# A change to a kernel

A Trainium2 kernel in Tile. Each change is traced through the code before it is run; then its result is given, and at the end why.

## The inputs

From the reference program:

~~~python
kernel_name = 'mk_metaformer_d2_conv_nhwc96_6f033f'
~~~

The reference program's inputs, by name, type and shape:

~~~text
x: float32 [1, 64, 64, 96]
L0_conv_in_proj_w: float32 [96, 384]
L0_conv_conv_w: float32 [192, 1, 3, 3]
L0_conv_conv_b: float32 [192]
L0_conv_x_proj_w: float32 [192, 38]
L0_conv_dt_proj_w: float32 [6, 192]
L0_conv_dt_proj_b: float32 [192]
L0_conv_A_log: float32 [192, 16]
L0_conv_D_skip: float32 [192]
L0_conv_out_proj_w: float32 [192, 96]
L0_conv_ln_g: float32 [192]
L0_conv_ln_b: float32 [192]
L0_ffn_W1: float32 [384, 96]
L0_ffn_b1: float32 [384]
L0_ffn_W2: float32 [96, 384]
L0_ffn_b2: float32 [96]
L1_conv_W_in: float32 [384, 96]
L1_conv_conv_w: float32 [192, 192, 3, 3]
L1_conv_conv_b: float32 [192]
L1_conv_x_proj_w: float32 [38, 192]
L1_conv_dt_proj_w: float32 [192, 6]
L1_conv_dt_proj_b: float32 [192]
L1_conv_A_logs: float32 [192, 16]
L1_conv_Ds: float32 [192]
L1_conv_W_out: float32 [96, 192]
L1_ffn_W1: float32 [384, 96]
L1_ffn_b1: float32 [384]
L1_ffn_W2: float32 [96, 384]
L1_ffn_b2: float32 [96]
~~~

## The kernel

This version passes the check below. Parts that the changes do not touch are left out, as marked.

~~~python
import math
from contextlib import ExitStack
import concourse.bass as bass
import concourse.tile as tile
from concourse import mybir
from concourse.masks import make_identity
from concourse._compat import with_exitstack
F32 = mybir.dt.float32
F16 = mybir.dt.float16
BF16 = mybir.dt.bfloat16
FP8 = mybir.dt.float8e5
I32 = mybir.dt.int32
# ... lines 13 to 15 left out
PSUM = bass.MemoryType.PSUM
DRAM = bass.MemoryType.DRAM
P = 128
HW = 64
L = HW * HW
NJ = L // P
CD = 96
DI = 192
# ... lines 24 to 26 left out
CH = 512
NCH = L // CH
ROWS = CH // HW
# ... lines 30 to 32 left out
NS = 4
SC = L // NS
XB, XC, XW = 32, 64, 80
EPS = 1e-12
DEAD = 104.5
TE = 160
BUCKETS = ((0, 1, 160), (1, 2, 80), (2, 4, 52), (4, 8, 32), (8, 16, 18))
TS = sum((n1 - n0) * t for n0, n1, t in BUCKETS)
TW = -(-TE // HW) * HW
LOG1P = (2.00000001, 0.66666322, 0.40024595, 0.27965158, 0.28157778)
def grid(ap):
    return ap.rearrange("p (a b) -> p a b", b=HW)
def cols(ap):
    return ap.rearrange("p (h w) -> p w h", w=HW)
def view(ap, order):
    return grid(ap) if order == 0 else cols(ap)
LANES = (slice(0, 64), slice(64, 128))
def place(c):
    return c % 4 // 2, c // 4 * 2 + c % 2
def chunk(c):
    return slice(c * CH, (c + 1) * CH)
def split_columns(ap):
    return ap.rearrange("p (b r w) -> p w b r", b=2, w=HW)
def by_half(ap):
    return ap.rearrange("p (w b h r) -> h p w b r", b=2, h=2, r=16)
class Net:
    def __init__(self, ctx, tc, x, out):
# ... lines 60 to 65 left out
        self.res = rp.tile([P, NCH, 4, CD], F32, tag="res", name="res")
        xv = x.rearrange("(c p j) d -> p c j d", c=NCH, j=4)
        for c in range(NCH):
# ... lines 69 to 75 left out
        self.one = self.column("one", 1.0)
# ... lines 77 to 80 left out
        self.low = self.column("low", 0.0)
    def column(self, name, value):
        if not hasattr(self, "columns"):
            self.columns = iter(self.cp.tile([P, 8], F32, tag="columns", name="columns").rearrange("p (n o) -> n p o", o=1))
# ... lines 85 to 89 left out
    def norm_chunk(self, pool, c, eps, dtype, name):
# ... lines 91 to 103 left out
        nc.scalar.activation(v, v, AF.Sqrt, bias=eps, scale=1.0 / CD)
# ... lines 105 to 108 left out
    def to_channels(self, t, xn, ident, to, order="c (p j) -> c j p", keep=lambda instruction: None):
# ... lines 110 to 114 left out
    def layer0(self, w, w1):
        nc, tc = self.nc, self.tc
        with ExitStack() as ctx:
            wp = ctx.enter_context(tc.tile_pool(name="mw0", bufs=1))
            yp = ctx.enter_context(tc.tile_pool(name="my0", bufs=1))
# ... lines 120 to 126 stand in the diff
            self.u_d = [self.scratch(f"u0{g}", [GP[g], L]) for g in range(2)]
            self.front0(wp, w, w1, pad)
            with tc.If(self.alive > 0):
                self.scan_all()
            self.open1(w1)
            self.back0()
    def weights0(self, wp, w):
        nc = self.nc
        def load(name, src, queue=nc.sync):
            t = wp.tile(list(src.shape), F32, tag=name, name=f"{name}0")
            queue.dma_start(t, src)
            return t
        def twice(name, src):
            t = wp.tile([P, src.shape[1]], F32, tag=name, name=f"{name}0")
            for r in LANES:
                nc.sync.dma_start(t[r], src[P:DI, :])
            return t
        def const(name, n):
            return wp.tile([P, n], F32, tag=name, name=name)
        self.w_in = load("w_in", w["w_in"], nc.scalar)
        self.cw = [load(f"cw{g}", w["conv_w"][g * P : (g + 1) * P, :], nc.scalar) for g in range(2)]
# ... lines 148 to 153 stand in the diff
                nc.sync.dma_start(self.na16[1][LANES[h], 8 * q : 8 * q + 8], w["a_log1"][LANES[q], :])
        self.a_log = [load(f"alog{g}", w[f"a_log{g}"]) for g in range(2)]
        w_out = [load("wo0", w["w_out"][0:P, :]), twice("wo1", w["w_out"])]
        self.wg, self.wb = [], []
        for to, name, at in ((self.wg, "wg", 3), (self.wb, "wb", 4)):
            for g in range(2):
                t = const(f"{name}{g}", CD)
                nc.gpsimd.tensor_scalar(t, w_out[g], self.vec[g][:, at : at + 1], None, ALU.mult)
                to.append(t)
# ... lines 163 to 166 left out
        for g in range(2):
            t = const(f"d4{g}", 1)
            nc.gpsimd.tensor_scalar(t, self.vec[g][:, 2:3], 4.0, None, ALU.mult)
            self.d4.append(t)
        self.dup = const("dup", P)
        for r in LANES:
            nc.vector.tensor_tensor(self.dup[:, r], self.ident[:, 0:64], self.ident[:, 64:128], ALU.add)
# ... lines 174 to 176 left out
        for i, t in enumerate(self.rows):
            nc.gpsimd.memset(t, 0.0)
            for k in range(2):
                if i == 2:
                    nc.gpsimd.memset(t[LANES[k], k : k + 1], 1.0 / DI)
                elif i == k:
# ... lines 183 to 189 stand in the diff
                    t,
                    self.dup[:, 0:64].unsqueeze(1).to_broadcast([P, 9, 64]),
                    self.cw[g].unsqueeze(2).to_broadcast([P, 9, 64]),
                    ALU.mult,
                )
            )
            self.diag.append(t)
    def prepare0(self):
        nc, keep = self.nc, self.keep
        for t in self.na16:
            keep(nc.scalar.activation(t, t, AF.Exp))
        keep(nc.scalar.activation(self.low, self.low, AF.Silu))
    def padded(self, li, pool):
        nc = self.nc
        pad = [pool.tile([P, HW + 2, HW + 2], F32, tag=f"pad{g}", name=f"pad{li}{g}") for g in range(2)]
        for t in pad:
# ... lines 206 to 211 stand in the diff
            t = ps.tile([P, CH], F32, tag=tag, name=f"in{name}{g}")
            keep(nc.tensor.matmul(t, self.w_in[:, g * P : (g + 1) * P], xt, start=True, stop=True))
            dst = pad[g][:, 1 + c * ROWS : 1 + (c + 1) * ROWS, 1 : HW + 1]
            (nc.scalar.copy if g == 0 else nc.vector.tensor_copy)(dst, grid(t))
    def front0(self, wp, w, w1, pad):
        nc, tc = self.nc, self.tc
        with ExitStack() as ctx:
            fp = ctx.enter_context(tc.tile_pool(name="f0", bufs=1))
            lp = ctx.enter_context(tc.tile_pool(name="ln0", bufs=2))
            ep = ctx.enter_context(tc.tile_pool(name="ends", bufs=1))
            pm = ctx.enter_context(tc.tile_pool(name="ps_m0", bufs=6, space=PSUM))
            pe = ctx.enter_context(tc.tile_pool(name="ps_e0", bufs=2, space=PSUM))
            xt = fp.tile([CD, L], F32, tag="xt", name="xt0")
            self.norm_in0(wp, lp, pm, pe, xt, pad)
# ... lines 226 to 235 stand in the diff
        def small(name, c):
            return lp.tile([P, 4], F32, tag=name, name=f"{name}a{c}")
        def wide(name, c):
            return lp.tile([P, 4, CD], F32, tag=name, name=f"{name}a{c}")
        def spread(t):
            return t.unsqueeze(2).to_broadcast([P, 4, CD])
        keep(nc.scalar.activation(small("lnr", "x")[:, 0:1], self.eps6, AF.Sqrt))
        warm = pe.tile([P, CH], F32, tag="e", name="warm")
        for i in range(20):
            keep(nc.tensor.matmul(warm[:, 0:P], self.ident, self.ident, start=True, stop=True))
        for i in range(NCH + 2):
            new, mid, old = (c if 0 <= c < NCH else None for c in (i, i - 1, i - 2))
# ... lines 248 to 255 stand in the diff
                keep(nc.scalar.activation(v[mid], v[mid], AF.Sqrt, bias=self.eps6, scale=1.0 / CD))
            if new is not None:
                m, x = small("lnm", new), self.res[:, new]
                keep(nc.vector.tensor_reduce(m, x, AX.X, ALU.add))
                xc[new] = wide("lnxc", new)
                keep(nc.vector.scalar_tensor_tensor(xc[new], spread(m), -1.0 / CD, x, ALU.mult, ALU.add))
                v[new] = wide("lnsq", new)
                keep(nc.scalar.activation(v[new], xc[new], AF.Square))
            if mid is not None:
                r, xn = small("lnr", mid), wide("lnxn", mid)
                keep(nc.vector.reciprocal(r, v.pop(mid)))
                keep(nc.vector.tensor_tensor(xn, xc.pop(mid), spread(r), ALU.mult, saturate=False))
                tr = pe.tile([P, CH], F32, tag="e", name=f"tr0{mid}")
                t4 = tr.rearrange("c (p j) -> c j p", j=4)
# ... lines 270 to 278 stand in the diff
                self.diagonals(wp)
    def image(self, pad, g, rows, c, tap):
        dy, dx = divmod(tap, 3)
        return pad[g][rows, c * ROWS + dy : c * ROWS + dy + ROWS, dx : dx + HW]
# ... lines 283 to 383 stand in the diff
        h, s = place(c)
        r = LANES[h]
        for j in range(4):
            at = [slice(k * CH + j, (k + 1) * CH, 4) for k in (c, s)]
            keep(nc.tensor.matmul(t[:, j, :], y[0][:, at[0]], w[0], start=True, stop=False))
            keep(nc.tensor.matmul(t[:, j, :], y[1][r, at[1]], w[1][r], start=False, stop=True))
    def scan_ends(self, ep, pm, ps, pad, beside):
        nc, keep = self.nc, self.keep
        beside = iter(beside)
        def others(n):
            for _ in range(n):
                next(beside)()
        def tile6(name, n=TE):
            return ep.tile([P, 6, n], F32, tag=name, name=name)
        keeps = ep.tile([P, TS], F32, tag="keeps", name="keeps")
# ... lines 399 to 404 left out
        least = ep.tile([P, nb + 2], F32, tag="least", name="least")
        for g in range(2):
            keep(
                nc.gpsimd.tensor_scalar(
                    least[:, nb + g : nb + g + 1], self.vec[g][:, 4:5], 0.0, 1e30, ALU.is_equal, ALU.mult
                )
            )
        ue, xe = tile6("ue", TW), ep.tile([XW, 4, TE], F32, tag="xe", name="xe")
        z, dt = tile6("ze"), tile6("dte")
        v, w = tile6("v", TS), tile6("w", TS)
        zz, p = v[:, :, 0:TE], w[:, :, 0:TE]
        def x_proj(d):
            t = ps.tile([P, CH], F32, tag="e", name=f"xe{d}")
            r = LANES[d % 2]
            keep(nc.tensor.matmul(t[0:XW, 0:TE], self.w_x[0], ue[:, d, 0:TE], start=True, stop=False))
            keep(nc.tensor.matmul(t[0:XW, 0:TE], self.w_x[1][r], ue[r, 4 + d // 2, 0:TE], start=False, stop=True))
            keep(nc.vector.tensor_scalar(xe[:, d, :], t[0:XW, 0:TE], self.gain[0:XW], None, ALU.mult))
        def dt_proj(j):
            t = ps.tile([P, 2, TE], F32, tag="e", name=f"de{j}")
            if j < 2:
                keep(nc.tensor.matmul(t, self.w_dt[:, 0:P], xe[0:RANK, 2 * j : 2 * j + 2, :], start=True, stop=True))
            else:
                for w, r in enumerate(LANES):
# ... lines 428 to 432 left out
            bias = self.vec[j // 2][:, 1:2]
            s = slice(2 * j, 2 * j + 2)
            keep(nc.scalar.activation(z[:, s, :], t, AF.Abs, bias=bias))
            keep(nc.scalar.activation(dt[:, s, :], t, AF.Relu, bias=bias))
            keep(nc.scalar.activation(z[:, s, :], z[:, s, :], AF.Sigmoid, bias=self.nln2, scale=-1.0))
            keep(nc.scalar.activation(zz[:, s, :], z[:, s, :], AF.Square))
        def log1p(j):
            s = slice(2 * j, 2 * j + 2)
            self.polynomial(z[:, s, :], zz[:, s, :], dt[:, s, :], p[:, s, :], keep)
        for turn in range(2):
            self.conv_ends(pm, ue, pad, 0, turn)
        self.silu_ends(ue, 0)
        self.conv_ends(pm, ue, pad, 1, 0)
        x_proj(0)
        x_proj(1)
        self.conv_ends(pm, ue, pad, 1, 1)
        self.silu_ends(ue, 1)
        dt_proj(0)
        others(2)
# ... lines 452 to 454 left out
        for i, at in enumerate((XB, XC)):
# ... lines 456 to 466 left out
            for way in range(2):
                nc.sync.dma_start(t[LANES[way], 4:6, :], by_way[way : way + 1].to_broadcast([64, 2, TS]))
            bc.append(t)
        others(1)
# ... lines 471 to 474 left out
        keep(nc.vector.tensor_tensor(ue[:, :, 0:TE], ue[:, :, 0:TE], dt, ALU.mult))
        sums = z
        for s in range(6):
            keep(nc.vector.tensor_tensor_scan(sums[:, s], keeps[:, 0:TE], dt[:, s], 0.0, ALU.mult, ALU.add))
        x = bc[0]
        buckets, o = [], 0
        for n0, n1, k in BUCKETS:
            buckets.append((n0, n1, n1 - n0, k, slice(o, o + (n1 - n0) * k)))
            o = buckets[-1][-1].stop
        for n0, n1, m, k, at in buckets:
            for g, s in ((0, slice(0, 4)), (1, slice(4, 6))):
                q = s.stop - s.start
                keep(
                    nc.vector.tensor_tensor(
                        v[:, s, at].rearrange("p s (n t) -> p s n t", n=m),
                        sums[:, s, 0:k].unsqueeze(2).to_broadcast([P, q, m, k]),
                        self.na16[g][:, n0:n1].unsqueeze(1).unsqueeze(3).to_broadcast([P, q, m, k]),
# ... lines 492 to 498 stand in the diff
                nc.vector.tensor_reduce(
                    least[:, i : i + 1], v[:, :, at.start + k - 1 : at.stop : k], AX.XY, ALU.min
                )
            )
        one = ep.tile([P, 1], F32, tag="least1", name="least1")
        keep(nc.vector.tensor_reduce(one, least, AX.X, ALU.min))
        for n0, n1, m, k, at in buckets:
            xp = x[:, :, at].rearrange("p s (n t) -> p s n t", n=m)
            keep(nc.vector.tensor_tensor(xp, xp, ue[:, :, 0:k].unsqueeze(2).to_broadcast([P, 6, m, k]), ALU.mult))
        keep(nc.scalar.activation(v, v, AF.Exp, scale=-1.0))
        keep(nc.vector.tensor_tensor(x, x, w, ALU.mult))
# ... lines 510 to 516 stand in the diff
            keep(nc.vector.tensor_tensor(x[:, s], x[:, s], v[:, s], ALU.mult))
        for n0, n1, m, k, at in buckets[1:]:
            add = x[:, :, at]
            if m > 1:
                add = sums[:, :, 0:k]
                states = x[:, :, at].rearrange("p s (n t) -> p s t n", n=m)
                keep(nc.vector.tensor_reduce(add, states, AX.X, ALU.add))
            keep(nc.vector.tensor_tensor(x[:, :, 0:k], x[:, :, 0:k], add, ALU.add))
        low = ep.tile([1, 1], F32, tag="low", name="low")
# ... lines 526 to 541 stand in the diff
        for way in range(2):
            add((y0[:, ::-1] if way else y0)[:, 0:TE], x[:, way])
            v = cols(y0)
            v = v[:, ::-1, ::-1] if way else v
            t = x[:, 2 + way]
            add(v[:, 0:whole, :], t[:, 0 : whole * HW].rearrange("p (w h) -> p w h", w=whole))
            add(v[:, whole, 0 : TE % HW], t[:, whole * HW : TE])
        add(y1[LANES[0], 0:TE], x[LANES[0], 4])
        add(y1[LANES[1], ::-1][:, 0:TE], x[LANES[1], 4])
        for way in range(2):
            for h, r in enumerate(LANES):
                v = split_columns(y1[r])
                v = v[:, ::-1, ::-1, ::-1] if way else v
                k = 1 - h if way else h
                t = yc[way][r]
                add(v[:, 0:whole], by_half(t[:, 0 : whole * HW])[k])
                add(v[:, whole, 0, :], t[:, whole * HW + 16 * k : whole * HW + 16 * k + 16])
    def scan_all(self):
        nc, tc = self.nc, self.tc
        with ExitStack() as ctx:
            up = ctx.enter_context(tc.tile_pool(name="ua", bufs=1))
            ps = ctx.enter_context(tc.tile_pool(name="ps_ua", bufs=4, space=PSUM))
            u = [up.tile([P, L], F32, tag=f"u{g}", name=f"ua{g}") for g in range(2)]
            nc.sync.dma_start(u[0], self.u_d[0])
            nc.scalar.activation(self.y[0], u[0], AF.Copy, scale=self.d4[0])
            for r in LANES:
                nc.sync.dma_start(u[1][r], self.u_d[1])
            for c in range(NCH):
                h, s = place(c)
                r = LANES[h]
                nc.scalar.activation(self.y[1][r, chunk(s)], u[1][r, chunk(c)], AF.Copy, scale=self.d4[1][r])
# ... lines 573 to 575 left out
        with tc.tile_pool(name="ps_ob", bufs=2, space=PSUM) as ps:
            for c in range(NCH):
                t = ps.tile([P, 4, CD], F32, tag="ob", name=f"ob{c}")
                self.out_proj(t, self.sz, self.wb, c)
                nc.vector.tensor_tensor(self.res[:, c], self.res[:, c], t, ALU.add)
    def projections(self, li, up, ps, u):
        nc, tc = self.nc, self.tc
        gain = self.gain
        with tc.tile_pool(name=f"pj{li}", bufs=1) as pj, tc.tile_pool(name=f"sp{li}", bufs=2) as sp:
            xd = [pj.tile([XW, L], F32, tag=f"xd{o}", name=f"xd{li}{o}") for o in range(2)]
            for o in range(2):
                for c in range(NCH):
                    t = ps.tile([P, CH], F32, tag="ps", name=f"xd{li}{o}{c}")
                    for g in range(2):
                        nc.tensor.matmul(
                            t[0:XW],
                            self.w_x[g][0 : GP[g]],
                            view(u[g][0 : GP[g], :], o)[:, c * ROWS : (c + 1) * ROWS, :],
# ... lines 594 to 602 left out
            for g in range(2):
                bias = self.vec[g][:, 1:2]
                for q in range(4):
                    z = sp.tile([P, n], F32, tag="z", name=f"z{li}{g}{q}")
                    dt = sp.tile([P, n], F32, tag="dt", name=f"dt{li}{g}{q}")
                    for h in range(n // CH):
# ... lines 609 to 617 left out
                        s = slice(h * CH, (h + 1) * CH)
                        nc.scalar.activation(z[:, s], t, AF.Abs, bias=bias)
                        nc.scalar.activation(dt[:, s], t, AF.Relu, bias=bias)
                    self.softplus(sp, z, dt, n, f"{li}{g}{q}")
                    at = slice(q * n, (q + 1) * n)
# ... lines 623 to 626 left out
    def softplus(self, sp, z, dt, n, name, p=None, keep=(None, None)):
        nc = self.nc
        act, dve = (k or (lambda instruction: None) for k in keep)
        act(nc.scalar.activation(z, z, AF.Sigmoid, bias=self.nln2, scale=-1.0))
        zz = sp.tile([P, n], F32, tag="zz", name=f"zz{name}")
        act(nc.scalar.activation(zz, z, AF.Square))
        if p is None:
# ... lines 634 to 642 left out
    def scan_group(self, g):
        nc, tc = self.nc, self.tc
        with ExitStack() as ctx:
            gp = ctx.enter_context(tc.tile_pool(name=f"sg0{g}", bufs=1))
            st = ctx.enter_context(tc.tile_pool(name=f"st0{g}", bufs=2))
            ps = ctx.enter_context(tc.tile_pool(name=f"ps_y0{g}", bufs=1, space=PSUM))
# ... lines 649 to 654 left out
            s0 = gp.tile([P, L], F32, tag="s0", name=f"s00{g}")
            nc.sync.dma_start(s0, self.dt_d[g])
            s1 = gp.tile([P, L], F32, tag="s1", name=f"s10{g}")
            for o in range(2):
                self.sum_dt(s0, s1, g, o)
                acc = [ps.tile([P, CH], F32, tag=f"acc{c}", name=f"acc0{g}{o}{c}") for c in range(NCH)]
                for k in range(GK[g]):
                    b, cc = self.load_bc(0, st, g, o, k)
                    nc.gpsimd.tensor_tensor(grid(b), grid(b), view(du, o), ALU.mult)
                    hs = self.states_cumsum(st, b, (s0, s1), a[:, k : k + 1], na[:, k : k + 1], f"{g}{o}{k}")
                    nc.vector.tensor_tensor(hs, hs, cc, ALU.mult)
                    for c in range(NCH):
                        nc.tensor.matmul(
                            acc[c],
                            self.ident if g == 0 else self.dup,
                            hs[:, chunk(c)],
# ... lines 671 to 673 left out
                for c in range(NCH):
                    if g == 0:
                        y = view(self.y[0], o)[:, c * ROWS : (c + 1) * ROWS, :]
                        nc.vector.tensor_tensor(y, y, grid(acc[c]), ALU.add)
                    elif o == 0:
                        h, s = place(c)
                        y = self.y[1][LANES[h], chunk(s)]
                        nc.vector.tensor_tensor(y, y, acc[c][LANES[h]], ALU.add)
                    else:
                        for h, r in enumerate(LANES):
                            y = split_columns(self.y[1][r])[:, c * ROWS : (c + 1) * ROWS]
                            nc.vector.tensor_tensor(y, y, by_half(acc[c][r])[h], ALU.add)
    def load_bc(self, li, st, g, o, k):
        nc = self.nc
        tiles = []
        for i, tag in enumerate("bc"):
# ... lines 690 to 696 left out
            tiles.append(t)
        return tiles
    def sum_dt(self, s0, s1, g, o):
        nc = self.nc
        ones = self.one.to_broadcast([P, L])
        if o == 0:
            nc.scalar.copy(s1, s0)
        else:
            nc.sync.dma_start(s0, self.dt_d[g])
            nc.scalar.copy(grid(s1), cols(s0))
        nc.vector.tensor_tensor_scan(s0, ones, s1, 0.0, ALU.mult, ALU.add)
# ... lines 708 to 710 left out
    def states_cumsum(self, st, b, sums, a, na, name):
# ... lines 712 to 714 left out
        for i in range(2):
            h = st.tile([P, L], F32, tag="h", name=f"h{name}{i}")
            nc.scalar.activation(h, sums[i], AF.Sigmoid, bias=self.lneps, scale=na)
            hs.append(h)
        for h in hs:
            nc.vector.tensor_tensor(h, h, b, ALU.mult)
        for i, h in enumerate(hs):
# ... lines 722 to 724 left out
        for i, h in enumerate(hs):
            for q in range(8):
                s = slice(q * n, (q + 1) * n)
                d = st.tile([P, n], F32, tag="d", name=f"d{name}{i}{q}")
                nc.scalar.activation(d, sums[i][:, s], AF.Exp, scale=a)
# ... lines 730 to 732 left out
    def open1(self, w):
# ... lines 734 to 736 left out
        self.pad1 = self.padded(1, kp)
        self.w_in1 = kp.tile([CD, 2 * P], F32, tag="w_in", name="w_in1")
        nc.sync.dma_start(self.w_in1, w["w_in"][:, 0 : 2 * P])
        self.cw1 = [kp.tile([P, 9, DI], F32, tag=f"cw{k}", name=f"cw1{k}") for k in range(2)]
        nc.sync.dma_start(self.cw1[0], w["conv_w"][0:P, :, 0:DI])
        for r in LANES:
            nc.sync.dma_start(self.cw1[1][r], w["conv_w"][P:DI, :, 0:DI])
    def back0(self):
        tc = self.tc
        self.xn_d = self.scratch("xn1", [CD, L])
        with ExitStack() as ctx:
            self.tp = ctx.enter_context(tc.tile_pool(name="af0", bufs=3))
            self.lp = ctx.enter_context(tc.tile_pool(name="al0", bufs=2))
            self.pa = ctx.enter_context(tc.tile_pool(name="ps_a0", bufs=3, space=PSUM))
            self.po = ctx.enter_context(tc.tile_pool(name="ps_o0", bufs=2, space=PSUM))
# ... lines 752 to 758 stand in the diff
                c0 = s // 2 * 4 + s % 2
                return (c0, c0 + 2) if 0 <= s < n else ()
            for s in range(-1, n + 1):
                if s + 1 < n:
# ... lines 763 to 778 left out
    def keep(self, instruction):
        self.tc.keep_in_program_order(instruction)
    def centred(self, s, chunks):
        nc, keep = self.nc, self.keep
        y0, y1 = self.y
        m = [self.pa.tile([P, CH], F32, tag="a", name=f"m{c}") for c in chunks]
        for t, c in zip(m, chunks):
            keep(nc.tensor.matmul(t, self.mean, y0[:, chunk(c)], start=True, stop=False))
        for t, r in zip(m, LANES):
            keep(nc.tensor.matmul(t, self.mean[r], y1[r, chunk(s)], start=False, stop=True))
        self.sq[s] = []
        for t, c, r in zip(m, chunks, LANES):
            nc.vector.tensor_tensor(y0[:, chunk(c)], y0[:, chunk(c)], t, ALU.subtract)
            nc.vector.tensor_tensor(y1[r, chunk(s)], y1[r, chunk(s)], t[r], ALU.subtract)
        for g, at in ((0, chunk(chunks[0])), (0, chunk(chunks[1])), (1, chunk(s))):
            sq = self.tp.tile([P, CH], F32, tag="sq", name=f"sq{s}{len(self.sq[s])}")
            nc.scalar.activation(sq, self.y[g][:, at], AF.Square)
            self.sq[s].append(sq)
            nc.gpsimd.tensor_tensor(self.y[g][:, at], self.y[g][:, at], self.sz[g][:, at], ALU.mult)
    def variance(self, s, chunks):
        nc = self.nc
        v = self.po.tile([2, CH], F32, tag="o", name=f"ov{s}")
        for i, sq in enumerate(self.sq.pop(s)):
            self.keep(nc.tensor.matmul(v, self.rows[i], sq, start=i == 0, stop=i == 2))
        sd = self.lp.tile([2, CH], F32, tag="osd", name=f"osd{s}")
        nc.scalar.activation(sd, v, AF.Sqrt, bias=self.eps5[0:2])
# ... lines 805 to 808 left out
        for k, c in enumerate(chunks):
# ... lines 810 to 819 left out
    def to_layer1(self, c):
        nc = self.nc
        xt = self.tp.tile([CD, CH], F32, tag="xt1", name=f"xt1{c}")
        t = self.pt.tile([P, CH], F32, tag="t", name=f"tr1{c}")
        self.to_channels(t, self.xn.pop(c), self.ident, xt, keep=self.keep)
        nc.sync.dma_start(self.xn_d[:, chunk(c)], xt)
        self.xt[c] = xt
    def keep_in_proj(self, c):
        self.in_proj(self.pa, "a", self.xt.pop(c), self.pad1, c, f"1{c}", self.keep)
    def layer1(self, w, pool):
# ... lines 830 to 833 left out
        self.u_d = [self.scratch(f"u1{g}", [GP[g], L]) for g in range(2)]
        gp = pool.enter_context(tc.tile_pool(name="first", bufs=1))
        self.du, self.dt0, self.dt1 = (gp.tile([P, L], F32, tag=t, name=f"{t}s") for t in ("du", "dt0", "dt1"))
        with ExitStack() as ctx:
            dp = ctx.enter_context(tc.tile_pool(name="dtc1", bufs=1))
            up = [ctx.enter_context(tc.tile_pool(name="u10", bufs=1))]
# ... lines 840 to 842 left out
            up.append(ctx.enter_context(tc.tile_pool(name="u11", bufs=1)))
            ps = ctx.enter_context(tc.tile_pool(name="ps_b1", bufs=2, space=PSUM))
# ... lines 845 to 855 left out
    def weights1(self, up, w):
        nc = self.nc
        def load(name, src, twice=False):
            t = up.tile([P if twice else src.shape[0], src.shape[1]], F32, tag=name, name=f"{name}1")
            for r in LANES if twice else (slice(0, src.shape[0]),):
# ... lines 861 to 864 left out
        self.vec = [load(f"vec{g}", w["vec"][g * P : (g + 1) * P, :]) for g in range(2)]
# ... lines 866 to 870 left out
    def conv_chunks(self, kp, ps, pc, up, c):
        nc = self.nc
        cw, pad = self.cw1, self.pad1
        u = [up[1 - g].tile([P, L // (2 + 2 * g)], F32, tag=f"u{g}", name=f"u1{g}{c}") for g in range(2)]
        self.xd = up[1].tile([XW, L // 2], F32, tag="xd", name=f"xd1{c}")
        def image(k, rows, n, tap):
            return self.image(pad, k, rows, n, tap)
# ... lines 878 to 895 left out
        out = [ps.tile([P, CH], F32, tag="cw", name=f"cw{c}{m}") for m in range(2)]
        for tap in range(9):
# ... lines 898 to 906 left out
        for tap in range(9):
# ... lines 908 to 921 left out
    def project_chunks(self, so, sp, ps, u, c, xs=None):
        nc, keep = self.nc, self.keep
        n = 2 * CH
        dma = nc.sync.dma_start
        half = (slice(0, L // 2), slice(L // 2, L))
# ... lines 927 to 957 left out
        def product(x, t):
            return lambda: keep(nc.vector.tensor_tensor(x, x, t, ALU.mult))
        for i in range(3):
            g = i // 2
            first = 0 if g else 2 * i
            bias = self.vec[g][:, 1:2]
# ... lines 964 to 1000 left out
                    t = ps.tile([P, CH], F32, tag="cw", name=f"du4{i}{m}")
# ... lines 1002 to 1045 left out
    def scans(self, xs, out):
        nc, tc, keep = self.nc, self.tc, self.keep
        with ExitStack() as ctx:
            gp = ctx.enter_context(tc.tile_pool(name="gate1", bufs=1))
# ... lines 1050 to 1060 left out
            part = [slice(j * SC, (j + 1) * SC) for j in range(NS)]
# ... lines 1062 to 1068 left out
            turn = [(list(range(NS)), list(range(NS))[::-1]), (list(range(NS))[::-1], list(range(NS)))]
            def slot(i, s):
                way = s // NS % 2
# ... lines 1072 to 1098 left out
            def decay(i, s):
                g, k = passes[i]
                o, way, back, j = slot(i, s)
# ... lines 1102 to 1106 left out
            def scan(i, s):
                o, way, back, j = slot(i, s)
# ... lines 1109 to 1156 left out
            half = CH // 2
# ... lines 1158 to 1309 left out
    def tail(self, ctx, ph, y, out, parts, rest):
        nc, tc, keep = self.nc, self.tc, self.keep
        tp = ctx.enter_context(tc.tile_pool(name="at1", bufs=3))
# ... lines 1313 to 1318 left out
        xc, v, xb, xt, hid, o16 = {}, {}, {}, {}, {}, {}
# ... lines 1320 to 1349 left out
        def turned(c):
# ... lines 1351 to 1354 left out
            xt[c] = tile3("xt", c, [CD, CH], BF16)
# ... lines 1356 to 1386 left out
        def finish(c):
            t = o16.pop(c)
            keep(nc.gpsimd.tensor_tensor(self.res[:, c], self.res[:, c], t, ALU.add))
            nc.sync.dma_start(ov[:, c], self.res[:, c])
        def pick(s):
            return order[s] if 0 <= s < NCH else None
        for s in range(-3, NCH + 1):
            new, mid, next_, old, done = (pick(s + d) for d in (3, 2, 1, 0, -1))
            steps = [
# ... lines 1396 to 1418 left out
        nc, w, keep = self.nc, self.w1, self.keep
# ... lines 1420 to 1430 left out
    def mlp_weights(self, pool, li, w):
# ... lines 1432 to 1445 left out
        with tc.tile_pool(name=f"fw{li}", bufs=1, side="right") as raw:
# ... lines 1447 to 1457 left out
    def mlp_turn(self, li, c):
        xt = self.tp.tile([CD, CH], BF16, tag="xt", name=f"xf{li}{c}")
        t = self.pt.tile([P, CH], BF16, tag="t", name=f"tf{li}{c}")
        self.to_channels(t, self.xb.pop(c), self.identb, xt, "c (j p) -> c j p", self.keep)
        self.xt[c] = xt
    def mlp_up(self, li, c):
        nc = self.nc
        w1, w2, b1, b2 = self.mlp_w[li]
        xt = self.xt.pop(c)
# ... lines 1467 to 1507 left out
def _layout(inputs):
# ... lines 1509 to 1513 left out
    for li in range(2):
        c, f = f"L{li}_conv_", f"L{li}_ffn_"
        if li == 0:
            w_in, w_x, w_dt = (n[c + k] for k in ("in_proj_w", "x_proj_w", "dt_proj_w"))
            w_out, a_log, d = (n[c + k] for k in ("out_proj_w", "A_log", "D_skip"))
            rest = [n[c + "ln_g"], n[c + "ln_b"]]
            conv_w = twice(n[c + "conv_w"].reshape(DI, 9))
        else:
            w_in, w_x, w_dt = (n[c + k].T for k in ("W_in", "x_proj_w", "dt_proj_w"))
            w_out, a_log, d = n[c + "W_out"].T, n[c + "A_logs"], n[c + "Ds"]
            rest = []
            conv_w = twice(n[c + "conv_w"].reshape(DI, DI, 9)).transpose(1, 2, 0)
        wide = np.zeros((DI, XW), w_x.dtype)
# ... lines 1527 to 1561 left out
~~~

## The check

Each version is built for the chip and then run in the instruction-level simulator with its race detector on. The run must end, and the outputs must be finite and agree with the reference within bounds. A version can fail by a data race, a semaphore race, a deadlock, NaN or inf, wrong values, a read of memory that it has not written, or a refusal by the build. The simulator fills memory that was never written with NaN and refuses most reads of bytes that still belong to an earlier tile. Tile gives a tile its slot at its first write; tiles of one tag take their slots in the order in which the code first writes them, while other ready work may be reordered; a deadlock over slots is found when the kernel is built. The race detector takes semaphore waits and drains, with what follows from them, as order. Queue order serves between TensorE's matmuls and transposes, except in the row-tile case below; on another engine it does not order a compute instruction's write after an earlier compute instruction's read, whatever the distance. It also counts as data races, when nothing orders them, two engines on one PSUM bank and 32-partition quadrant, reads included; two matmuls from different row tiles of one tiling mode into one bank and quadrant; and two Pool instructions in which different Q7 cores both read or both write the same 16 partitions, the cores being counted from each operand's start partition. A wait on an engine's compute instruction covers its earlier compute instructions. Most reads of SBUF or PSUM bytes last written under another tensor's name are refused, padding included.

## Change 1, to the kernel above

~~~diff
--- before.py
+++ after.py
@@ -120,7 +120,7 @@
             pp = ctx.enter_context(tc.tile_pool(name="pad0", bufs=1))
             self.weights0(wp, w)
             self.y = [yp.tile([P, L // (1 + g)], F32, tag=f"y{g}", name=f"y0{g}") for g in range(2)]
-            pad = self.padded(0, pp)
+            pad = self.padded0(pp)
             self.bc_d = [self.scratch(f"bc0{o}", [2, NST, L]) for o in range(2)]
             self.dt_d = [self.scratch(f"dt0{g}", [P, L]) for g in range(2)]
             self.du_d = [self.scratch(f"du0{g}", [P, L]) for g in range(2)]
@@ -148,6 +148,12 @@
         self.vec = [load(f"vec{g}", w["vec"][g * P : (g + 1) * P, :], nc.scalar) for g in range(2)]
         self.w_x = [load("wx0", w["w_x"][0:P, :]), twice("wx1", w["w_x"])]
         self.w_dt = load("w_dt", w["w_dt"])
+        self.w_turned = wp.tile([CD, P], F32, tag="w_turned", name="w_turned0")
+        turned = wp.tile([P, 9], F32, tag="cw_turned", name="cw_turned0")
+        for k, r in enumerate(LANES):
+            nc.gpsimd.tensor_copy(self.w_turned[:, LANES[1 - k]], self.w_in[:, r])
+            nc.sync.dma_start(turned[r], w["conv_w"][LANES[1 - k], :])
+        self.cw.append(turned)
         self.na16 = [load("na0", w["a_log0"]), wp.tile([P, NST], F32, tag="na1", name="na10")]
         for h in range(2):
             for q in range(2):
@@ -183,7 +189,7 @@
                     nc.gpsimd.memset(t[:, k : k + 1], 1.0 / DI)
     def diagonals(self, wp):
         self.diag = []
-        for g in range(2):
+        for g in range(3):
             t = wp.tile([P, 9, 64], F32, tag=f"diag{g}", name=f"diag{g}")
             self.keep(
                 self.nc.vector.tensor_tensor(
@@ -206,6 +212,16 @@
             nc.gpsimd.memset(t[:, 0 : HW + 2 : HW + 1, :], 0.0)
             nc.gpsimd.memset(t[:, 1 : HW + 1, 0 : HW + 2 : HW + 1], 0.0)
         return pad
+    def padded0(self, pool):
+        nc = self.nc
+        a = pool.tile([P, 2, HW // 2 + 2, HW + 2], F32, tag="pad0", name="pad00")
+        nc.gpsimd.memset(a[:, 0, 0], 0.0)
+        nc.gpsimd.memset(a[:, 1, HW // 2 + 1], 0.0)
+        nc.gpsimd.memset(a[:, :, :, 0 : HW + 2 : HW + 1], 0.0)
+        b = pool.tile([P, HW + 2, HW + 2], F32, tag="pad1", name="pad01")
+        nc.gpsimd.memset(b[:, 0 : HW + 2 : HW + 1, :], 0.0)
+        nc.gpsimd.memset(b[:, 1 : HW + 1, 0 : HW + 2 : HW + 1], 0.0)
+        return [a, b]
     def in_proj(self, ps, tag, xt, pad, c, name, keep=lambda instruction: None):
         nc = self.nc
         for g in range(2):
@@ -226,10 +242,10 @@
             self.prepare0()
             self.mlp_weights(wp, 0, w)
             self.mlp_weights(self.cp, 1, w1)
-            self.sz = [pad[g].rearrange("p a b -> p (a b)")[:, 0 : L // (1 + g)] for g in range(2)]
+            flat = [pad[0].rearrange("p k a b -> p (k a b)"), pad[1].rearrange("p a b -> p (a b)")]
+            self.sz = [t[:, 0 : L // (1 + g)] for g, t in enumerate(flat)]
             beside = self.conv0(pm, pad) + self.gate0(pm, xt)
-            x = self.scan_ends(ep, pm, pe, pad, beside)
-            self.add_ends(pm, x)
+            self.add_ends(*self.scan_ends(ep, pm, pe, pad, beside))
     def norm_in0(self, wp, lp, pm, pe, xt, pad):
         nc, keep = self.nc, self.keep
         xc, v, t = {}, {}, {}
@@ -248,8 +264,14 @@
             if old is not None:
                 t[old] = [pm.tile([P, CH], F32, tag="m", name=f"in0{old}{g}") for g in range(2)]
                 for g in range(2):
-                    w = self.w_in[:, g * P : (g + 1) * P]
+                    w = self.w_in[:, g * P : (g + 1) * P] if g or old < NCH // 2 else self.w_turned
                     keep(nc.tensor.matmul(t[old][g], w, xt[:, chunk(old)], start=True, stop=True))
+                half = old - NCH // 2 + 1
+                if half in (0, 1):
+                    edge = pm.tile([P, CH], F32, tag="m", name=f"edge{half}")[:, 0:HW]
+                    at = L // 2 - HW * (1 - half)
+                    w = self.w_in[:, 0:P] if half else self.w_turned
+                    keep(nc.tensor.matmul(edge, w, xt[:, at : at + HW], start=True, stop=True))
             if mid is not None:
                 sq, v[mid] = v[mid], small("lnv", mid)
                 keep(nc.vector.tensor_reduce(v[mid], sq, AX.X, ALU.add))
@@ -270,9 +292,15 @@
                 for j in range(4):
                     keep(nc.tensor.transpose(t4[0:CD, j, :], xn[:, j, :], self.ident))
             if old is not None:
-                dst = [pad[g][:, 1 + old * ROWS : 1 + (old + 1) * ROWS, 1 : HW + 1] for g in range(2)]
+                k, at = divmod(old, NCH // 2)
+                dst = [
+                    pad[0][:, k, 1 + at * ROWS : 1 + (at + 1) * ROWS, 1 : HW + 1],
+                    pad[1][:, 1 + old * ROWS : 1 + (old + 1) * ROWS, 1 : HW + 1],
+                ]
                 keep(nc.scalar.copy(dst[0], grid(t[old][0])))
                 keep(nc.vector.tensor_copy(dst[1], grid(t.pop(old)[1])))
+                if half in (0, 1):
+                    keep(nc.vector.tensor_copy(pad[0][:, 1 - half, half * (HW // 2 + 1), 1 : HW + 1], edge))
             if mid is not None:
                 keep(nc.scalar.copy(xt[:, chunk(mid)], tr[0:CD]))
             if i == 2:
@@ -283,101 +311,122 @@
     def conv_ends(self, pm, ue, pad, o, turn):
         nc, keep = self.nc, self.keep
         n = TW // HW
+        self.pad0_0, self.pad1_0 = pad
         if turn == 0:
             self.ends = [pm.tile([P, TW], F32, tag="m", name=f"ec{o}{k}") for k in range(3)]
         t = self.ends
         for tap in range(9):
             dy, dx = divmod(tap, 3)
-            def product(t, to, g, r, way):
-                at = (HW - n) * way
-                if o == 0:
-                    v = pad[g][r, at + dy : at + dy + n, dx : dx + HW]
-                else:
-                    v = pad[g][r, dy : dy + HW, at + dx : at + dx + n]
-                keep(nc.tensor.matmul(t[to], self.diag[g][r, tap], v, start=tap == 0, stop=tap == 8))
+            def product(t, g, r, at):
+                at = (slice(at[0] + dy, at[0] + dy + at[1]), slice(at[2] + dx, at[2] + dx + at[3]))
+                v = self.pad1_0[r, at[0], at[1]] if g == 1 else self.pad0_0[r, g // 2, at[0], at[1]]
+                keep(nc.tensor.matmul(t, self.diag[g][r, tap], v, start=tap == 0, stop=tap == 8))
             for k, r in enumerate(LANES):
                 way = (turn + k) % 2
-                product(t[way], r, 0, r, way)
-            product(t[2], LANES[turn], 1, LANES[1 - turn], turn)
+                turned = LANES[1 - k]
+                if o:
+                    h = HW // 2
+                    to = slice(h * n * way, h * n * (way + 1))
+                    product(t[0][r, to], 0, r, (0, h, (HW - n) * way, n))
+                    product(t[1][turned, to], 2, r, (0, h, (HW - n) * way, n))
+                elif way:
+                    product(t[1][turned], 2, r, (HW // 2 - n, n, 0, HW))
+                else:
+                    product(t[0][r], 0, r, (0, n, 0, HW))
+            at = (HW - n) * turn
+            product(t[2][LANES[turn]], 1, LANES[1 - turn], (0, HW, at, n) if o else (at, n, 0, HW))
     def silu_ends(self, ue, o):
         nc, keep = self.nc, self.keep
         b0, b1 = (self.vec[g][:, 0:1] for g in range(2))
         t = self.ends
-        def segment(to, t, way, bias):
+        def segment(to, t, way, bias, part=None):
             if o:
-                t = t.rearrange("p (h w) -> p w h", h=HW)
+                n = TW // HW
+                t = t.rearrange("p (h w) -> p w h", w=n)
                 t = t[:, ::-1, ::-1] if way else t
-                to = to.rearrange("p (w h) -> p w h", h=HW)
+                to = to.rearrange("p (w h) -> p w h", w=n)
+                if part is not None:
+                    half = HW // 2
+                    k = 1 - part if way else part
+                    to = to[:, :, half * k : half * (k + 1)]
             elif way:
                 t = t[:, ::-1]
             keep(nc.scalar.activation(to, t, AF.Silu, bias=bias))
         for way in range(2):
-            segment(ue[:, 2 * o + way], t[way], way, b0)
+            to = ue[:, 2 * o + way]
+            if o:
+                for part in range(2):
+                    segment(to, t[part][:, TW // 2 * way : TW // 2 * (way + 1)], way, b0, part)
+            else:
+                segment(to, t[way], way, b0)
         for way, r in enumerate(LANES):
             segment(ue[r, 4 + o], t[2][r], way, b1[r])
     def conv0(self, pm, pad):
         nc, keep = self.nc, self.keep
-        def finish(g, t, c, to, stores):
-            keep(nc.scalar.activation(to, t, AF.Silu, bias=self.vec[g][:, 0:1]))
-            for r, at in stores:
-                nc.sync.dma_start(self.u_d[g][:, at], to[r])
+        half = NCH // 2
         tiles = {}
-        def taps(c0, k, turn, some):
-            pair = (c0 + k, c0 + k + 2)
-            if turn == 0 and some[0] == 0:
-                for c in pair:
-                    tiles[0, c] = pm.tile([P, CH], F32, tag="m", name=f"cab{c}")
-                if k == 0:
-                    for s in (c0 // 2, c0 // 2 + 1):
-                        tiles[1, s] = pm.tile([P, CH], F32, tag="m", name=f"ccc{s}")
-            for tap in some:
-                ends = dict(start=tap == 0, stop=tap == 8)
-                for c, r in zip(pair[::-1] if turn else pair, LANES):
-                    keep(nc.tensor.matmul(tiles[0, c][r], self.diag[0][r, tap], self.image(pad, 0, r, c, tap), **ends))
-                if k == 0:
-                    for c in (c0 + 3, c0) if turn else (c0 + 2, c0 + 1):
-                        h, s = place(c)
-                        r, to = LANES[1 - h], tiles[1, s][LANES[h]]
-                        keep(nc.tensor.matmul(to, self.diag[1][r, tap], self.image(pad, 1, r, c, tap), **ends))
-            if turn and some[-1] == 8:
-                for c in pair:
-                    finish(0, tiles.pop((0, c)), c, self.y[0][:, chunk(c)], [(slice(0, P), chunk(c))])
-                if k == 0:
-                    for s in (c0 // 2, c0 // 2 + 1):
-                        at = [(r, chunk(c0 + s % 2 + 2 * h)) for h, r in enumerate(LANES)]
-                        finish(1, tiles.pop((1, s)), s, self.y[1][:, chunk(s)], at)
-        def step(*args):
-            return lambda: taps(*args)
-        def scale(c0):
-            return lambda: self.scaled(c0)
+        def tile(*key):
+            if key not in tiles:
+                tiles[key] = pm.tile([P, CH], F32, tag="m", name=f"c{key[0]}{key[1]}")
+            return tiles[key]
+        def finish(g, n, at):
+            to = self.y[g][:, chunk(n)]
+            keep(nc.scalar.activation(to, tiles.pop((g, n)), AF.Silu, bias=self.vec[g][:, 0:1]))
+            for r, c in at:
+                nc.sync.dma_start(self.u_d[g][:, chunk(c)], to[r])
+        def wide(c0, turn, tap):
+            def f():
+                dy, dx = divmod(tap, 3)
+                for k, r in enumerate(LANES):
+                    c = c0 + (k + turn) % 2
+                    at = slice(c * ROWS + dy, c * ROWS + dy + ROWS)
+                    for lower in range(2):
+                        keep(
+                            nc.tensor.matmul(
+                                tile(0, c + half * lower)[LANES[k ^ lower]],
+                                self.diag[2 * lower][r, tap],
+                                pad[0][r, lower, at, dx : dx + HW],
+                                start=tap == 0,
+                                stop=tap == 8,
+                            )
+                        )
+                if turn and tap == 8:
+                    for c in (c0, c0 + half, c0 + 1, c0 + 1 + half):
+                        finish(0, c, [(slice(0, P), c)])
+            return f
+        def narrow(s0, tap):
+            def f():
+                for s, r in zip((s0, s0 + 1), LANES):
+                    for h, to in enumerate(LANES):
+                        v = self.image(pad, 1, r, s0 * 2 + s % 2 + 2 * h, tap)
+                        keep(nc.tensor.matmul(tile(1, s)[to], self.diag[1][r, tap], v, start=tap == 0, stop=tap == 8))
+                if tap == 8:
+                    for s in (s0, s0 + 1):
+                        finish(1, s, [(to, s0 * 2 + s % 2 + 2 * h) for h, to in enumerate(LANES)])
+            return f
         steps = []
-        for c0 in range(0, NCH, 4):
-            steps += [step(c0, k, turn, (tap,)) for k in range(2) for turn in range(2) for tap in range(9)]
-            steps.append(scale(c0))
+        for i in range(2):
+            steps += [wide(2 * i, turn, tap) for turn in range(2) for tap in range(9)]
+            steps += [narrow(2 * i, tap) for tap in range(9)]
         return steps
     def gate0(self, pm, xt):
         nc, keep = self.nc, self.keep
-        def step(s, h, z1):
+        def step(s):
             def f():
-                c = s // 2 * 4 + s % 2 + 2 * h
-                x = xt[:, chunk(c)]
-                if h == 0:
-                    z1.append(pm.tile([P, CH], F32, tag="m", name=f"z1{s}"))
-                z0 = pm.tile([P, CH], F32, tag="m", name=f"z0{c}")
-                keep(nc.tensor.matmul(z0, self.w_in[:, 2 * P : 3 * P], x, start=True, stop=True))
-                keep(nc.tensor.matmul(z1[0][LANES[h]], self.w_in[:, 3 * P : 3 * P + 64], x, start=True, stop=True))
-                keep(nc.scalar.activation(self.sz[0][:, chunk(c)], z0, AF.Silu))
-                if h:
-                    keep(nc.scalar.activation(self.sz[1][:, chunk(s)], z1[0], AF.Silu))
+                c0 = s // 2 * 4 + s % 2
+                z = [pm.tile([P, CH], F32, tag="m", name=f"z{s}{i}") for i in range(3)]
+                for t, c in zip(z, (c0, c0 + 2)):
+                    keep(nc.tensor.matmul(t, self.w_in[:, 2 * P : 3 * P], xt[:, chunk(c)], start=True, stop=True))
+                for r, c in zip(LANES, (c0, c0 + 2)):
+                    w = self.w_in[:, 3 * P : 3 * P + 64]
+                    keep(nc.tensor.matmul(z[2][r], w, xt[:, chunk(c)], start=True, stop=True))
+                for t, to in zip(z, [self.sz[0][:, chunk(c)] for c in (c0, c0 + 2)] + [self.sz[1][:, chunk(s)]]):
+                    keep(nc.scalar.activation(to, t, AF.Silu))
             return f
-        steps = []
-        for s in range(NCH // 2):
-            z1 = []
-            steps += [step(s, h, z1) for h in range(2)]
-        return steps
-    def scaled(self, c0):
+        return [step(s) for s in range(NCH // 2)]
+    def scaled(self, i):
         for g in range(2):
-            y = self.y[g][:, c0 * CH // (1 + g) : (c0 + 4) * CH // (1 + g)]
+            y = self.y[g].rearrange("p (a i b) -> p i a b", i=2, b=2 * CH)[:, i]
             self.keep(self.nc.scalar.activation(y, y, AF.Copy, scale=self.d4[g]))
     def out_proj(self, t, y, w, c, keep=lambda instruction: None):
         nc = self.nc
@@ -492,7 +541,7 @@
                         ALU.mult,
                     )
                 )
-        others(28)
+        others(15)
         keep(nc.scalar.activation(w, v, AF.Sigmoid, bias=self.lneps))
         for i, (n0, n1, m, k, at) in enumerate(buckets):
             keep(
@@ -510,7 +559,11 @@
         keep(nc.vector.tensor_tensor(v, v, bc[1], ALU.mult))
         t = ps.tile([P, CH], F32, tag="e", name="leastt")
         keep(nc.tensor.matmul(t[0:1, 0:P], one, self.ident, start=True, stop=True))
-        others(51)
+        others(9)
+        others(18)
+        self.scaled(0)
+        others(9 + 2)
+        self.scaled(1)
         for s in range(6):
             keep(nc.vector.tensor_tensor_scan(x[:, s], keeps, x[:, s], 0.0, ALU.mult, ALU.add))
         for s in (slice(0, 3), slice(3, 6)):
@@ -526,16 +579,18 @@
         keep(nc.vector.tensor_reduce(low, t[0:1, 0:P], AX.X, ALU.min))
         alive = self.cp.tile([1, 1], I32, tag="alive", name="alive")
         keep(nc.vector.tensor_scalar(alive, low, DEAD, None, ALU.is_lt))
+        x = x[:, :, 0:TE]
+        yc = [pm.tile([P, TE], F32, tag="m", name=f"yc{w}") for w in range(2)]
+        for t, r in zip(yc, LANES):
+            keep(nc.tensor.matmul(t, self.dup[r], x[r, 5], start=True, stop=True))
+        others(2)
         self.alive = nc.values_load(
             alive, min_val=0, max_val=1, skip_runtime_bounds_check_because="the result of a comparison"
         )
-        return x[:, :, 0:TE]
-    def add_ends(self, pm, x):
+        return x, yc
+    def add_ends(self, x, yc):
         nc = self.nc
         y0, y1 = self.y
-        yc = [pm.tile([P, TE], F32, tag="m", name=f"yc{w}") for w in range(2)]
-        for w, r in enumerate(LANES):
-            nc.tensor.matmul(yc[w], self.dup[r], x[r, 5], start=True, stop=True)
         def add(to, t):
             nc.vector.tensor_tensor(to, to, t, ALU.add)
         whole = TE // HW
@@ -752,7 +807,6 @@
             self.ph = ctx.enter_context(tc.tile_pool(name="ps_h0", bufs=2, space=PSUM))
             self.pt = ctx.enter_context(tc.tile_pool(name="ps_t0", bufs=1, space=PSUM))
             self.w_in = self.w_in1
-            self.keep(self.nc.scalar.activation(self.low, self.low, AF.Sqrt))
             n = NCH // 2
             self.sq, self.factor, self.xb, self.xn, self.xt, self.hid = {}, {}, {}, {}, {}, {}
             def chunks(s):
~~~

### Trace

1. The diff, in order.
   - layer0 takes `pad` from `padded0`.
   - weights0 adds `w_turned` [96,128], `cw_turned` [128,9] and `self.cw[2]`.
   - `diagonals` builds three tiles.
   - `padded0` makes pad0 [128,2,34,66]; pad1 stays [128,66,66].
   - front0 flattens pad0 for `sz` and chains `add_ends`.
   - norm_in0 picks the weight by half and adds `edge` (tag "m", 6 banks).
   - conv_ends, silu_ends, conv0, gate0 and scaled get new tiles and indices.
   - The `others` counts change, and `yc` moves ahead of `values_load`.
   - back0 loses one Sqrt activation on `self.low`.

2. New weights. `nc.gpsimd.tensor_copy(self.w_turned[:, LANES[1 - k]], self.w_in[:, r])` is SBUF to SBUF on Pool. Columns 0:64 go to 64:128, then the reverse, so all 128 columns are written. Both copies start at partition 0, so each Q7 core keeps its own 16 partitions. `turned[r]` is loaded from conv_w rows 64:128 and then 0:64. diag2 therefore holds swapped channels, and both of its sources are written before `diagonals` reads them.

3. Is every byte of pad0 written? The memsets cover row 0 of half 0, row 33 of half 1 and columns 0 and 65 of all 68 rows. The corners are written twice by Pool with the same zeros, from the same start partition, and Tile tracks that write-after-write. Chunk old=0 writes half 0 rows 1:9, old=3 rows 25:33, old=4 half 1 rows 1:9, old=7 rows 25:33. That leaves row 33 of half 0 and row 0 of half 1. At old=3, half=0: `at` = 2048-64 (image row 31), the weight is w_turned, and the target is `pad[0][:, 1, 0]`. At old=4, half=1: `at` = 2048 (row 32), the weight is plain, and the target is `pad[0][:, 0, 33]`. Both gaps are filled.

4. Do the channels agree? `... if g or old < NCH // 2 else self.w_turned` gives the upper half plain lanes and the lower half swapped lanes. The edge weights follow the half they land in. xt at old=3 or 4 was copied one trip earlier, when that chunk was `mid`. Banks in a trip: two for `t[old]` plus one edge, out of six, all read in the same trip.

5. conv_ends, o=0 (n=3). Turn 0: k=0 puts rows 0..2 into t[0] lane 0 from row tile 0; k=1 has way 1, reads half 1 from 29, output rows 61..63, into t[1] lane 0 from row tile 1. Turn 1 gives t[1] lane 1 from row tile 0 and t[0] lane 1 from row tile 1. Each bank and quadrant sees one row tile. The swapped lane is undone by `turned = LANES[1 - k]`.

6. conv_ends, o=1. t[0][r, 96*way:96*way+96] takes 32 rows by 3 columns of the upper half; t[1][turned] takes the lower half. Question: does the second turn's `start` destroy the first turn's 96 columns? The first turn has finished tap 8 by then, and the Trainium skill's PSUM page says a first-matmul flag clears bits, not data. The row tile per lane is again constant (t[0] lane k from k, t[1] lane 1-k from k). No loss.

7. silu_ends, o=1. The input of 96 becomes [P,3,32], and the output of 192 becomes [P,3,64]. For way 1, part 1 (rows 63 down to 32) goes to k=0, positions 0:32, and part 0 to 32:64. That is the reversed sequence. t[2] has 64*3 columns with w=3, the same order as h=64 gave.

8. conv0, wide. Turn 0, c0=0: row tile 0 writes tile c0 lane 0 and tile c0+4 lane 1; row tile 1 writes tile c0+1 lane 1 and tile c0+5 lane 0. Turn 1 adds row tile 0 on c0+1 lane 0 and c0+5 lane 1, and row tile 1 on c0 lane 1 and c0+4 lane 0. No quadrant of a bank receives two row tiles. The last pair, c0=2, c=3, tap 6: rows 26:34 of 34, in bounds. Four tiles are live.

9. conv0, narrow. s=0 uses row tile 0 for both lanes (c=0,2), s=1 row tile 1 (c=1,3); s0=2 gives 4,6 and 5,7, matching `place`. Each bank has one row tile. Two banks are used after the wide tiles are finished.

10. The counts. There are 2*(18+9)=54 conv steps and 4 gate steps, 58 in all. The printed calls are 2+1+15+9+18+11+2 = 58. Lines 452-454 and 471-474 are left out, but the old totals, 74+8 = 82 = 2+1+28+51, leave no hidden call. After 45 steps both first-pass kinds (27 steps) are complete, so `scaled(0)` touches y0 chunks 0,1,4,5 and y1 columns 0:1024, exactly those finished. After 56, all 54 conv steps are done before `scaled(1)`. The stores of u_d precede the in-place scaling and read the same tile, so Tile tracks the write after read.

11. Does gate0 overwrite pad while the convolution still reads it? `sz` is a view of the same pad tiles, 4096 of 4488 and 2048 of 4356 columns. Steps 55 to 58 follow all convolution matmuls, and Tile orders the activations after those reads. s=0..3 cover chunks (0,2),(1,3),(4,6),(5,7).

12. Slots around `yc`. Two yc banks stay live until add_ends, while two gate steps need three tiles each. Six slots leave four; the second step reuses the slots its predecessor's activations release, and those do not depend on add_ends. Even if a gate tile took a yc slot, it would wait on DVE additions that need no gate result, so no cycle forms. The yc matmuls, K=64 from row tiles 0 and 1, go to separate banks, and x is final there. add_ends reads yc inside the same pool scope, with one PSUM input per addition.

13. Space grows by 2304 + 512 + about 64 + 528 bytes, some 3.3 KiB. The printed large tiles (res, y, pads, xt, the ends pool, ln) come to about 171 KiB, which leaves about 37 KiB of 208 for the weights and the rest. Some lines are left out, so the total is not exact.

14. The removed Sqrt wrote only `self.low`, which none of the printed lines reads afterwards. The Trainium skill's ScalarE page has table loads placed by the compiler, so this costs time, not values.

15. Forecast: the riskiest new accesses are the halves of pad0 and the lane-crossing PSUM outputs. The edge copies at old=3 and old=4 and the `LANES[k ^ lower]` assignment close them. What remains is the unseen space total and slot behaviour, and neither points to a failure. A pass is expected.

Verdict before the run: it passes the check (chance of passing: 86 in 100).

### Result

The version passed the check. It also gave the right result on a Trainium2 chip.

## Why change 1 passed

A near version failed with a data race:

~~~text
PsumBankConflict: PSUM bank conflict (core 0): PE WRITE(ec11_567) and the earlier PE WRITE(ec11_567) both use PSUM bank 2, partitions 0-31, and nothing orders them: the earlier instruction is PE instruction #168 and engine PE is only synchronized with PE instructions through #124. PSUM collision: two Tensor Engine matmuls from different row tiles (stationary operands at SBUF partitions 64 and 0, tiling mode 64x64) write the same PSUM bank quadrant (partitions 0-63 and 0-63) without ordering. The PE array runs different row tiles of one tiling mode concurrently; on trn2 this is NRT error 1004 (PSUM_COLLISION) at 4 or more fp32 columns per matmul and silently wrong sums at 1-2 columns.
[cut]
~~~

From that version to this one:

~~~diff
--- before.py
+++ after.py
@@ -327,6 +327,7 @@
                 if o:
                     h = HW // 2
-                    product(t[way][r, 0 : h * n], 0, r, (0, h, (HW - n) * way, n))
-                    product(t[way][turned, h * n : TW], 2, r, (0, h, (HW - n) * way, n))
+                    to = slice(h * n * way, h * n * (way + 1))
+                    product(t[0][r, to], 0, r, (0, h, (HW - n) * way, n))
+                    product(t[1][turned, to], 2, r, (0, h, (HW - n) * way, n))
                 elif way:
                     product(t[1][turned], 2, r, (HW // 2 - n, n, 0, HW))
@@ -339,14 +340,24 @@
         b0, b1 = (self.vec[g][:, 0:1] for g in range(2))
         t = self.ends
-        def segment(to, t, way, bias):
+        def segment(to, t, way, bias, part=None):
             if o:
-                t = t.rearrange("p (h w) -> p w h", h=HW)
+                n = TW // HW
+                t = t.rearrange("p (h w) -> p w h", w=n)
                 t = t[:, ::-1, ::-1] if way else t
-                to = to.rearrange("p (w h) -> p w h", h=HW)
+                to = to.rearrange("p (w h) -> p w h", w=n)
+                if part is not None:
+                    half = HW // 2
+                    k = 1 - part if way else part
+                    to = to[:, :, half * k : half * (k + 1)]
             elif way:
                 t = t[:, ::-1]
             keep(nc.scalar.activation(to, t, AF.Silu, bias=bias))
         for way in range(2):
-            segment(ue[:, 2 * o + way], t[way], way, b0)
+            to = ue[:, 2 * o + way]
+            if o:
+                for part in range(2):
+                    segment(to, t[part][:, TW // 2 * way : TW // 2 * (way + 1)], way, b0, part)
+            else:
+                segment(to, t[way], way, b0)
         for way, r in enumerate(LANES):
             segment(ue[r, 4 + o], t[2][r], way, b1[r])
~~~

The weakest place is `conv_ends` with `o=1`, where each bank is filled over two turns. The near version chose the bank by `way = (turn + k) % 2` and wrote it with `product(t[way][r, 0 : h * n], 0, r, ...)` and `product(t[way][turned, h * n : TW], 2, r, ...)`.

In turn 0, k=1 put row tile 1 (partition 64) into lane 0 of `t[1]`. In turn 1, k=0 put row tile 0 into that lane's other columns. The message fits: `ec11` is `t[1]` for `o=1`, its partitions 0-63 written from stationary partitions 64 and 0. The message does not name the taps.

The rule is in the message and the PSUM skill page: matmuls from different row tiles of one tiling mode may not share a bank and quadrant unordered. Disjoint columns do not help, and queue order does not serve.

The passing version fixes the bank by image half and moves `way` into the columns: `product(t[0][r, to], 0, r, ...)` and `product(t[1][turned, to], 2, r, ...)`. Lane k of `t[0]` and lane 1-k of `t[1]` then see only row tile k. `segment(..., part)` puts the halves back in sequence order.

The version passed on the chip. The near version's chip run is not run; by the skill page, products of 96 columns would risk error 1004.

The trace in hindsight. The forecast was right. Step 6 decided it: "t[0] lane k from k, t[1] lane 1-k from k" is the assignment that the near version broke, and step 7 recounts the regrouping that goes with it. In step 10, "exactly those finished" holds for the first pass only: by step 45 the second wide pass has also finished y0 chunks 2, 3, 6 and 7, which `scaled(0)` leaves alone. Recounted: 54 convolution plus 4 gate steps make 58, equal to the printed calls; 2304 + 512 + 64 + 528 is 3408 bytes. Step 13 rested on left-out lines for its total, and step 12 partly on an assumption about which slot a gate tile takes. The successful build and run settle the space and slot doubts for this version. Step 15 named the halves of pad0 and the lane-crossing PSUM outputs as riskiest, but closed the latter only by `LANES[k ^ lower]` of the main convolution; the near fault lay in the lane-crossing outputs of the end convolution of step 6.

To carry over. When a change splits a row-tiled TensorE product across lanes, banks and turns, list for each bank and quadrant the row tile of every matmul over all turns; disjoint columns and queue order do not separate two row tiles of one tiling mode there.
